# Multi-head attention with relative biases, a six-node attention graph, and normalisation

A Trainium2 kernel in raw Bass, and a series of changes to it. Each change is traced through the code, then its result is given.

The part under study, `graph`, runs 24 attention units of 32 steps each, with every engine walking its own instruction stream. For each unit PE multiplies bf16-split queries and keys twice. One pass works in `psM`, where vector reduces 64 pieces to row maxima in `mx`. The other works in the `psS` ring, widened by `psM` in the last unit, where scalar takes the exponentials. PE transposes the maxima through `psX`, a bank it also uses for projections, values and outputs; scalar empties that bank, and gpsimd splits the maxima and normalises the contexts. Counting semaphores such as `mx_ready`, `mx_done`, `mt_ready`, `mt_copied` and `pj_copied` order all of this, so each wait names an item by its count and holds only if both sides count the same items.

## The inputs

The reference program's inputs, by name, type and shape:

~~~text
L0_attn_x: float32 [4, 1024, 128]
L0_attn_mask: bool [4, 256]
L0_attn_W_qk: float32 [128, 1024]
L0_attn_W_v: float32 [128, 128]
L0_attn_W_out: float32 [128, 128]
L0_attn_b_out: float32 [128]
L0_attn_conv: float32 [8, 21]
L0_ffn_ew: float32 [6, 3]
L0_ffn_act_w: float32 [6]
L0_ffn_We: float32 [20, 128, 128]
L0_ffn_be: float32 [20, 128]
L0_ffn_Wq: float32 [6, 128, 128]
L0_ffn_Wk: float32 [6, 128, 128]
L0_ffn_Wv: float32 [6, 128, 128]
L0_ffn_Wo: float32 [6, 128, 128]
L0_ffn_ln_g: float32 [128]
L0_ffn_ln_b: float32 [128]
~~~

## The kernel

This version passes the check below. Parts that the changes do not touch are left out, as marked.

~~~python
from contextlib import ExitStack
import numpy as np
import concourse.bass as bass
from concourse import mybir
F32 = mybir.dt.float32
F32R = mybir.dt.float32r
BF16 = mybir.dt.bfloat16
ACT = mybir.ActivationFunctionType
ALU = mybir.AluOpType
AX = mybir.AxisListType
P = 128
BATCH, TOK, DIM = 4, 1024, 128
HEADS, QUAD, DV = 8, 4, 16
SLOT = 32
CHUNK = 512
NCHUNK = TOK // CHUNK
KB = TOK // P
BPC = CHUNK // P
DQK = 64
MAXPOS = 10
NREL = 2 * MAXPOS + 1
SCALE_A = DQK ** -0.5
KROWS_A = 96
MROW_A = DQK
WIN = 2 * P + MAXPOS
EPS_X = 1e-5
EPS_G = 1e-6
NE = 512
HALF_STEPS = NCHUNK * KB
PIECES = QUAD * KB
NODES = 6
UNITS = NODES * BATCH
SCALE_B = DV ** -0.5
TERMS = ((0, 0), (0, 1), (1, 0), (1, 1), (0, 2), (2, 0))
MROW_B = DV * len(TERMS)
KROWS_B = MROW_B + 3
UNIT_STEPS = 2 * HALF_STEPS
PAIRS = (UNITS - 4) // 2
WP_COLS = 2 * P + 2
WF_COLS = 2 * P + 1
# ... lines 41 to 59 left out
def chain(eng, sem, base):
    n = [0]
    def link(ins):
        n[0] += 1
        ins.then_inc(sem, 1)
        eng.wait_ge(sem, base + n[0])
    return link
def program(nc, x, w_qk, w_v, w_out, b_out, conv, conv_rev, ew, act_w, We, be, Wq, Wk, Wv, Wo, ln_g, ln_b,
            ident, exchange, out):
    def dram(name, shape):
        return nc.dram_tensor(name, shape, F32, kind="Internal").ap()
# ... lines 71 to 77 left out
    partd = nc.dram_tensor("partd", [P, 2, 3, TOK], BF16, kind="Internal").ap()
    x_rows = x.rearrange("b (t p) d -> b p t d", p=P)
    out_rows = out.rearrange("b (t p) d -> b p t d", p=P)
    with ExitStack() as ctx:
        def psum(name, n):
            return ctx.enter_context(nc.psum_tensor(name, [P, n], F32))
# ... lines 84 to 87 left out
        sid = ctx.enter_context(nc.sbuf_tensor("ident_sb", [P, P], F32))
        stored = ctx.enter_context(nc.semaphore("node_stored"))
        with nc.sbuf_tensor("tab_scores", [P, 2, HEADS, WIN], F32) as tabS, \
                nc.sbuf_tensor("tab_maxima", [P, 2, HEADS, WIN], F32R) as tabM:
# ... lines 92 to 97 left out
def allocators(nc, ctx):
    def sb(name, shape, dt=F32):
        return ctx.enter_context(nc.sbuf_tensor(name, shape, dt))
    def sem(name):
        return ctx.enter_context(nc.semaphore(name))
    return sb, sem
def prelude(nc, psM, psS, psX, sid, exchange, x_rows, conv, conv_rev, ew, act_w, We, be, Wq, Wk, Wv, Wo, ident,
            xnt, ext, wpd, wvd, wfd, tabS, tabM):
    EDGES, EDGE = edges(), We.shape[0]
# ... lines 107 to 145 left out
        def table(n):
            return tabS[:, n // HEADS, n % HEADS] if n < 2 * HEADS else tabM[:, n // HEADS - 2, n % HEADS]
# ... lines 148 to 310 left out
def score_ring(last):
    return 6 if last else 2
def score_bank(psS, psM, n, last):
    k = n % score_ring(last)
    return psS[k][:] if k < 2 else psM[k // 2 - 1][:, CHUNK * (k % 2):CHUNK * (k % 2) + CHUNK]
def denominators_turned(nc, dve, c32, den, g, ring, o_copied, den_step, steady):
    copied = known(dve, g + 1)
    dve.wait_ge(steady, 1)
    dve.wait_ge(o_copied, copied)
    nc.vector.transpose(den[:], c32[:, ring]).then_inc(den_step, 1)
def denominators_inverted(nc, dve, den, inv, wide, q, g, cn_done, den_step):
    turned, inverted = known(dve, 3 * g + 1), known(dve, 3 * g + 2)
    if not (isinstance(g, int) and g == 0):
        used = known(dve, g)
        dve.wait_ge(cn_done, used)
    dve.wait_ge(den_step, turned)
    nc.vector.reciprocal(inv[:], den[:].rearrange("p (k r) -> p k r", r=SLOT)[:, :, DV * (1 - q)]).then_inc(den_step, 1)
    dve.wait_ge(den_step, inverted)
    nc.vector.tensor_copy(wide[q][:, :, DV * q:DV * q + DV],
                          inv[:].unsqueeze(2).to_broadcast([P, CHUNK // SLOT, DV])).then_inc(den_step, 1)
def inverses_turned(nc, dve, rec, wide, q, g, rec_ready, den_step, steady):
    spread = known(dve, 3 * g + 3)
    dve.wait_ge(steady, 1)
    dve.wait_ge(den_step, spread)
    nc.vector.transpose(rec[:], wide[q][:].rearrange("p k r -> p (k r)")).then_inc(rec_ready, 1)
def first_attention(nc, psM, psS, psO, psX, sid, x_rows, w_qk, w_v, w_out, b_out, conv, xnt, x1d, node, tabS, tabM,
                    stored):
    with ExitStack() as ctx:
# ... lines 339 to 384 left out
        PJ = 8
        PJ_ORDER = [(qk, j, c) for j in range(2) for qk in range(2) for c in range(NCHUNK)]
        TWICE_STEP = {2: 0, 3: 1, 5: 4, 6: 5}
        Q_PJ = [n for n in range(PJ) if not PJ_ORDER[n][0]]
        V_STEP, MT_STEP, FIRST_M, M_STEPS = 4, 15, 4, 11
        FO = {0: 5, 1: 11}
        FT = {0: 8, 1: 14}
        def pieces_at(s):
            first, last = (min(max(0, n), M_STEPS) for n in (s - FIRST_M, s - FIRST_M + 1))
            return range(PIECES * first // M_STEPS, PIECES * last // M_STEPS)
        def pj_bank(n):
            return psM[n % 4 // 2][:, CHUNK * (n % 2):CHUNK * (n % 2) + CHUNK]
        with nc.Block() as block:
            @block.sync
            def _(sp):
# ... lines 400 to 406 left out
                for q in range(2):
                    for i in range(QUAD):
                        h = QUAD * q + i
                        sp.dma_start(wo[SLOT * i + DV * q:SLOT * i + DV * q + DV], w_out[h * DV:(h + 1) * DV, :]).then_inc(w_in, D16)
                def maxima(hh, q):
                    sp.wait_ge(mt_copied, hh + 1)
                    for k in range(2):
                        row = qlm[q][MROW_A + k:MROW_A + k + 1, :, :].bitcast(F32)
                        sp.dma_start(row.rearrange("o i (t n) -> o (i t) n", t=KB), mhl[:, k].bitcast(F32)).then_inc(mrow, D16)
                def x1_store(b, c):
                    f = NCHUNK * b + c
                    sp.wait_ge(x1_ready, f + 1)
                    sp.dma_start(x1d[one(f)].rearrange("o p t d -> (o p) t d"), x1[:]).then_inc(x1_out, D16)
# ... lines 420 to 456 left out
            def _(pe):
                def project(hh, q, n):
                    qk, j, c = PJ_ORDER[n]
                    if q == 0 and n == 0:
                        pe.wait_ge(xn_in, (hh // 2 + 1) * D16)
                    if n >= 4:
                        pe.wait_ge(pj_low, PJ * hh + n - 3)
                    elif n == 0 and not (isinstance(hh, int) and hh == 0):
                        pe.wait_ge(mx_done, PIECES * hh)
                    col = qk * HEADS * DQK + (QUAD * q + 2 * j) * DQK
                    pe.matmul(pj_bank(n), wqk[:, col:col + P], xnb[:, CHUNK * c:CHUNK * c + CHUNK],
                              start=True, stop=True).then_inc(pj_ready, 1)
                def values(hh, q):
                    for kb in range(KB):
                        ins = pe.matmul(psX[:, 64 * kb:64 * kb + 64], xnb[:, P * kb:P * kb + P],
                                        wv[:, 64 * q:64 * q + 64], start=True, stop=True)
                    ins.then_inc(v_ready, 1)
                def maxima(hh, q, p):
                    i, qb = p // KB, p % KB
                    if p < 2:
                        pe.wait_ge(pj_low, PJ * hh + PJ - 2 + 2 * p)
                    if p % (2 * KB) == 0:
                        pe.wait_ge(q_twice, 4 * hh + 2 * (p // (2 * KB) + 1))
                    if not (isinstance(hh, int) and hh == 0 and p < 2):
                        pe.wait_ge(mx_done, PIECES * hh + p - 1)
                    for kc in range(NCHUNK):
                        s, lo, hi, at = side(qb, kc)
                        ins = pe.matmul(psM[p % 2][:, CHUNK * kc:CHUNK * kc + CHUNK], qhh[q][:, i, P * qb:P * qb + P],
                                        khl[q][:, i, CHUNK * kc:CHUNK * kc + CHUNK], start=True, stop=hi == 0)
                        if hi:
                            ins = pe.matmul(psM[p % 2][:, CHUNK * kc + lo:CHUNK * kc + hi], idr[:],
                                            tabM[:, s, QUAD * q + i, at:at + hi - lo], start=False, stop=True)
                    ins.then_inc(mx_ready, 1)
                def turn_maxima(hh):
                    pe.wait_ge(mx_final, hh + 1)
                    pe.transpose(psX[0:PIECES, 0:P], mx[:], sid[:]).then_inc(mt_ready, 1)
                def scores(hh, q, s, i, last):
                    n, ring = QUAD * s + i, score_ring(last)
# ... lines 495 to 501 left out
                    elif n == 2:
                        pe.wait_ge(mx_done, PIECES * (hh + 1))
                    kb, qc = s % KB, s // KB
                    if s < KB and i == 0:
# ... lines 506 to 526 left out
                def output(b, c):
                    pe.wait_ge(cn_done, 2 * NCHUNK * b + NCHUNK + c + 1)
                    for t in range(BPC):
                        ins = pe.matmul(psX[:, P * t:P * t + P], cn[:, 1, c, P * t:P * t + P], wo[:],
                                        start=True, stop=True)
                    ins.then_inc(fo_ready, 1)
# ... lines 533 to 612 left out
                def values(hh, q):
                    act.wait_ge(v_ready, hh + 1)
                    act.activation(vs[q][:, :, :, DV * q:DV * q + DV], psX[:].rearrange("p (k i d) -> p k i d", k=KB, i=QUAD),
                                   ACT.Identity).then_inc(v_copied, 1)
                def root(b, c):
                    act.wait_ge(ve_ready, NCHUNK * b + c + 1)
                    act.activation(sd[:], mv[:, :, 1], ACT.Sqrt).then_inc(sd_ready, 1)
# ... lines 620 to 625 left out
                def context_copy(g, ring):
                    act.wait_ge(pv_done, KB * (g + 1))
                    if not (isinstance(g, int) and g < 2):
                        act.wait_ge(cn_done, g - 1)
                    act.activation(c32[:, ring], psO[:], ACT.Identity).then_inc(o_copied, 1)
# ... lines 631 to 673 left out
            def _(dve):
                def low(hh, q, n):
# ... lines 676 to 683 left out
                    ins.then_inc(pj_low, 1)
                def maxima(hh, p):
                    dve.wait_ge(mx_ready, PIECES * hh + p + 1)
                    if p == 0 and not (isinstance(hh, int) and hh == 0):
                        dve.wait_ge(mx_final, hh)
                    nc.vector.tensor_reduce(mx2[:, p], psM[p % 2][:].rearrange("p (c n) -> p c n", c=NCHUNK), AX.X,
                                            ALU.max).then_inc(mx_done, 1)
                def maxima_final(hh, q):
                    dve.wait_ge(mx_done, PIECES * (hh + 1))
                    nc.vector.tensor_tensor(mx3[:], mx2[:], cm[:, QUAD * q:QUAD * q + QUAD].rearrange(
                        "p i t c -> p (i t) c"), ALU.add).then_inc(mx_biased, 1)
# ... lines 695 to 698 left out
                def turned_maxima(hh):
                    dve.wait_ge(mt_ready, hh + 1)
                    if not (isinstance(hh, int) and hh == 0):
                        dve.wait_ge(mrow, 2 * hh * D16)
                    nc.vector.tensor_copy(mhl[:, 0], psX[0:PIECES, 0:P]).then_inc(mt_high, 1)
                    dve.wait_ge(mt_high, hh + 1)
                    nc.vector.tensor_tensor(mhl[:, 1], psX[0:PIECES, 0:P], mhl[:, 0].bitcast(F32),
                                            ALU.subtract).then_inc(mt_copied, 1)
# ... lines 707 to 792 left out
            def _(pool):
                def normalise(hh, q, c):
                    g = NCHUNK * hh + c
                    pool.wait_ge(rec_ready, g + 1)
                    if not (isinstance(hh, int) and hh < 2):
                        pool.wait_ge(fo_ready, hh - q - NCHUNK + c + 1)
                    if not q:
                        nc.gpsimd.tensor_tensor(cn[:, 0, c], c32[:, c], rec[:], ALU.mult).then_inc(cn_done, 1)
                        return
                    nc.gpsimd.tensor_tensor(cn[:, 1, c], c32[:, c], rec[:], ALU.mult).then_inc(cn_alone, 1)
                    pool.wait_ge(cn_alone, hh + c)
                    nc.gpsimd.tensor_tensor(cn[:, 1, c], cn[:, 1, c], cn[:, 0, c], ALU.add).then_inc(cn_done, 1)
                def again(hh, q, kb):
                    start = isinstance(hh, int) and hh == 0
# ... lines 807 to 812 left out
                    cols = slice(P * kb, P * kb + P)
                    nc.gpsimd.tensor_scalar(khm[0:DQK, :, cols], khl[q][0:DQK, :, cols].bitcast(F32), 0.0, None, ALU.add
                                            ).then_inc(k_again, 1)
                def half(hh, q, first, last):
                    if not (first and q == 0):
                        normalise(hh - 1, 1 - q, 1)
                    if not last:
                        for kb in range(2):
                            again(hh + 1, 1 - q, kb)
                    normalise(hh, q, 0)
                    if not last:
                        for kb in range(2, KB):
                            again(hh + 1, 1 - q, kb)
                for q in range(2):
                    nc.gpsimd.memset(qlm[q][DQK:KROWS_A].bitcast(F32), 0.0)
                nc.gpsimd.memset(khm[DQK:KROWS_A].bitcast(F32), 0.0).then_inc(padded, 1)
                pool.wait_ge(padded, 1)
                nc.gpsimd.memset(khm[MROW_A:MROW_A + 2].bitcast(F32), -1.0).then_inc(padded, 1)
                for kb in range(KB):
                    again(0, 0, kb)
# ... lines 833 to 838 left out
                half(2 * BATCH - 1, 1, False, True)
                normalise(2 * BATCH - 1, 1, 1)
def known(eng, value):
    return value if isinstance(value, int) else eng.snap(eng.to_reg(value))
def one(i):
    return slice(i, i + 1) if isinstance(i, int) else bass.ds(i, 1)
def graph(nc, psM, psS, psO, psX, sid, wpd, wvd, wfd, node, partd, stored):
    with ExitStack() as ctx:
# ... lines 847 to 855 left out
        wp, wv, wf = sb("wp", [P, WP_COLS]), sb("wv_b", [P, P]), sb("wf", [P, WF_COLS])
        mx = sb("mx_b", [P, 2 * PIECES])
        m32, mrest = sb("m32_b", [PIECES, P]), sb("mrest", [PIECES, P])
        mpart = sb("mpart", [PIECES, 3, P], BF16)
        c32, rec = sb("c32_b", [P, 2, CHUNK]), sb("rec_b", [P, CHUNK])
        den, inv = sb("den_b", [P, CHUNK]), sb("inv_b", [P, CHUNK // SLOT])
# ... lines 862 to 866 left out
        p_in, v_in, f_in = sem("b_p_in"), sem("b_v_in"), sem("b_f_in")
        pj_ready, pj_copied, split_done, rest_done = (
            sem("b_pj_ready"), sem("b_pj_copied"), sem("b_split_done"), sem("b_rest_done"))
        spilled = sem("b_spilled")
        stacked = [sem("b_stacked0"), sem("b_stacked1")]
        v_ready, v_copied = sem("b_v_ready"), sem("b_v_copied")
        mx_ready, mx_done = sem("b_mx_ready"), sem("b_mx_done")
        mt_ready, mt_copied, mp_step, mp_done = sem("b_mt_ready"), sem("b_mt_copied"), sem("b_mp_step"), sem("b_mp_done")
        mrow = [sem("b_mrow0"), sem("b_mrow1")]
        s_ready, exp_done, pv_done = sem("b_s_ready"), sem("b_exp_done"), sem("b_pv_done")
        cn_alone = sem("b_cn_alone")
        o_copied, den_step, rec_ready, cn_done = sem("b_o_copied"), sem("b_den_step"), sem("b_rec_ready"), sem("b_cn_done")
        fin_ready, fin_copied = sem("b_fin_ready"), sem("b_fin_copied")
        PJ = 2 * NCHUNK
        NS = QUAD * UNIT_STEPS
        NM = 2 * PIECES
        NG = 2 * NCHUNK
        STACK = 2 * len(TERMS) * D16
        PER_STEP = NM // UNIT_STEPS
        PJ_STEP = {10: 0, 12: 1, 14: 2, 16: 3}
        V_STEP = {6: 0, 8: 1}
        MT1_STEP, FIN1_STEP, MT0_STEP, FIN0_STEP = 1, 5, 18, 29
        AHEAD = PIECES + 4
        MT_FIRST = (23, 13)
        GROUP_STEP = {KB * g + 1: g for g in range(NG)}
        def is_first(u):
            return isinstance(u, int) and u == 0
        def pieces_at(u, s, look):
            if is_first(u):
                return ([(0, p) for p in range(AHEAD, NM)] + [(1, p) for p in range(NM)])[3 * s:3 * s + 3]
            return [(u + 1, p) for p in range(PER_STEP * s, PER_STEP * (s + 1))] if look >= 1 else []
        def is_mt(u, s, q):
            return s == (MT_FIRST[q] if is_first(u) else (MT0_STEP, MT1_STEP)[q])
        def split(eng, vec, w, n):
            qk, c = n // NCHUNK, n % NCHUNK
            cols = slice(CHUNK * c, CHUNK * c + CHUNK)
            eng.wait_ge(pj_copied, PJ * w + n + 1)
            if not (is_first(w) and n == 0):
                eng.wait_ge(split_done, PJ * w + n)
            vec.tensor_tensor(part[:, qk, 1, cols], full[:, qk, cols], part[:, qk, 0, cols], ALU.subtract)
            vec.tensor_tensor(rest[:], full[:, qk, cols], part[:, qk, 0, cols], ALU.subtract).then_inc(rest_done, 1)
            eng.wait_ge(rest_done, PJ * w + n + 1)
            vec.tensor_tensor(part[:, qk, 2, cols], rest[:], part[:, qk, 1, cols], ALU.subtract).then_inc(split_done, 1)
        with nc.Block() as block:
            @block.sync
            def _(sp):
                def row(t, i):
                    return t[one(i)].rearrange("o p n -> (o p) n")
                def at(value):
                    return known(sp, value)
                def load_projection(w):
                    used, there = at(PJ * w), at(NCHUNK * D16 * (w + 1))
                    c, query_at = at(w // BATCH), at(w)
                    key_at = at(w % BATCH + w // (5 * BATCH) * BATCH)
                    if not is_first(w):
                        sp.wait_ge(pj_copied, used)
                    sp.wait_ge(stored, there)
                    sp.dma_start(wp[:], row(wpd, c)).then_inc(p_in, D16)
# ... lines 925 to 940 left out
                def spill(w):
                    sp.wait_ge(split_done, PJ * (w + 1))
                    sp.dma_start(partd, part[:]).then_inc(spilled, D16)
# ... lines 944 to 967 left out
                def unit(u, par, look):
                    if look >= 1:
                        stack(u + 1, 1 - par, 1)
                    if look >= 2:
                        load_projection(u + 2)
                    if look >= 1:
                        load_values(u + 1)
                    maxima_rows(u, par, 1)
                    if not is_first(u):
                        store(u - 1, 1)
                    load_residual(u)
                    if look >= 2:
                        spill(u + 2)
                        stack(u + 2, par, 0)
                    if look >= 1:
                        maxima_rows(u + 1, 1 - par, 0)
                    store(u, 0)
# ... lines 985 to 1003 left out
            def _(pe):
                def project(w, n):
                    qk, c = n // NCHUNK, n % NCHUNK
                    if n == 0:
                        pe.wait_ge(p_in, 3 * D16 * (w + 1))
                    pe.matmul(psX[:], wp[:, P * qk:P * qk + P], (xq, xk)[qk][:, CHUNK * c:CHUNK * c + CHUNK],
                              start=True, stop=True).then_inc(pj_ready, 1)
                def values(w, n):
                    if n == 0:
                        pe.wait_ge(v_in, 2 * D16 * (w + 1))
                    for t in range(BPC):
                        kb = BPC * n + t
                        ins = pe.matmul(psX[:, P * t:P * t + P], xv[:, P * kb:P * kb + P], wv[:],
                                        start=True, stop=True)
                    ins.then_inc(v_ready, 1)
                def maxima(w, par, p):
                    h, qb = p // KB, p % KB
                    if p % PIECES == 0:
                        pe.wait_ge(stacked[p // PIECES], STACK * (w + 1))
                    if not (is_first(w) and p < 2):
                        pe.wait_ge(mx_done, NM * w + p - 1)
                    for kc in range(NCHUNK):
                        ins = pe.matmul(psM[p % 2][:, CHUNK * kc:CHUNK * kc + CHUNK],
                                        qs[par][0:MROW_B, h, P * qb:P * qb + P],
                                        ks[par][0:MROW_B, h, CHUNK * kc:CHUNK * kc + CHUNK], start=True, stop=True)
                    ins.then_inc(mx_ready, 1)
                def turn_maxima(w, q):
                    pe.wait_ge(mx_done, NM * w + PIECES * (q + 1))
                    pe.transpose(psX[0:PIECES, 0:P], mx[:, PIECES * q:PIECES * q + PIECES], sid[:]).then_inc(mt_ready, 1)
                def scores(u, par, s, i, last):
                    n, ring = QUAD * s + i, score_ring(last)
# ... lines 1035 to 1040 left out
                    elif n == 2:
                        pe.wait_ge(mx_done, NM * (u + 1))
                    h, qc, kb = QUAD * (s // HALF_STEPS) + i, s // KB % NCHUNK, s % KB
                    pe.matmul(score_bank(psS, psM, n, last), ks[par][0:KROWS_B, h, P * kb:P * kb + P],
                              qs[par][0:KROWS_B, h, CHUNK * qc:CHUNK * qc + CHUNK],
                              start=True, stop=True).then_inc(s_ready, 1)
                def contexts(u, par, s):
# ... lines 1048 to 1051 left out
                    if kb == 0 and not (is_first(u) and g == 0):
                        pe.wait_ge(o_copied, NG * u + g)
                    for i in range(QUAD):
                        ins = pe.matmul(psO[SLOT * i:SLOT * i + SLOT, :], vs[par][:, kb, QUAD * (s // HALF_STEPS) + i],
                                        pt[:, s % 2, i], start=kb == 0, stop=kb == KB - 1)
                    ins.then_inc(pv_done, 1)
                def output(u, c):
                    pe.wait_ge(f_in, 2 * D16 * (u + 1))
                    pe.wait_ge(cn_done, NG * u + NCHUNK + c + 1)
                    pe.matmul(psX[:], wf[:, 0:P], xf[:, CHUNK * c:CHUNK * c + CHUNK], start=True, stop=False)
                    pe.matmul(psX[:], wf[:, P:2 * P], cn[:, 1, c], start=False, stop=True).then_inc(fin_ready, 1)
                def unit(u, par, look):
                    for s in range(UNIT_STEPS):
                        scores(u, par, s, 0, look == 0)
                        scores(u, par, s, 1, look == 0)
                        for w, p in pieces_at(u, s, look)[:2]:
                            maxima(w, 0 if is_first(w) else 1 - par, p)
                        if is_mt(u, s, 1):
                            if is_first(u):
                                pe.wait_ge(pj_copied, PJ * 2 + 2)
                            else:
                                pe.wait_ge(fin_copied, NCHUNK * u - 1)
                            turn_maxima(u, 1)
                        if s == FIN1_STEP and not is_first(u):
                            pe.wait_ge(mt_copied, 2 * (u + 1))
                            output(u - 1, 1)
                        if s in V_STEP and look >= 1:
                            if V_STEP[s]:
                                pe.wait_ge(v_copied, 2 * (u + 1) + 1)
                            elif is_first(u):
                                pe.wait_ge(mt_copied, 1)
                            else:
                                pe.wait_ge(fin_copied, NCHUNK * u)
                            values(u + 1, V_STEP[s])
                        if s in PJ_STEP and look >= 2:
                            if PJ_STEP[s]:
                                pe.wait_ge(pj_copied, PJ * (u + 2) + PJ_STEP[s])
                                if is_first(u) and PJ_STEP[s] == 2:
                                    pe.wait_ge(mt_copied, 2)
                            else:
                                pe.wait_ge(v_copied, 2 * (u + 2))
                            project(u + 2, PJ_STEP[s])
                        if is_mt(u, s, 0) and look >= 1:
                            if look >= 2:
                                pe.wait_ge(pj_copied, PJ * (u + 3))
                            else:
                                pe.wait_ge(v_copied, 2 * (u + 2))
                            turn_maxima(u + 1, 0)
                        if s == FIN0_STEP:
                            if look >= 1:
                                pe.wait_ge(mt_copied, 2 * (u + 1) + 1)
                            else:
                                pe.wait_ge(fin_copied, NCHUNK * u)
                            output(u, 0)
                        scores(u, par, s, 2, look == 0)
                        scores(u, par, s, 3, look == 0)
                        if s:
                            contexts(u, par, s - 1)
                        elif not is_first(u):
                            contexts(u - 1, 1 - par, UNIT_STEPS - 1)
                        for w, p in pieces_at(u, s, look)[2:]:
                            maxima(w, 0 if is_first(w) else 1 - par, p)
                for n in range(PJ):
                    if n:
                        pe.wait_ge(pj_copied, n)
                    project(0, n)
                for n in range(2):
                    if n:
                        pe.wait_ge(v_copied, n)
                    else:
                        pe.wait_ge(pj_copied, PJ)
                    values(0, n)
                for p in range(AHEAD):
                    maxima(0, 0, p)
                    n = p // 4
                    if p % 4 == 3 and n < PJ:
                        if n:
                            pe.wait_ge(pj_copied, PJ + n)
                        else:
                            pe.wait_ge(v_copied, 2)
                        project(1, n)
                    if p == PIECES + 1:
                        pe.wait_ge(pj_copied, 2 * PJ)
                        turn_maxima(0, 0)
                pe.wait_ge(minus, 1)
                unit(0, 0, 2)
                with pe.Fori(0, PAIRS) as i:
                    unit(2 * i + 1, 1, 2)
                    unit(2 * i + 2, 0, 2)
                unit(UNITS - 3, 1, 2)
                unit(UNITS - 2, 0, 1)
                unit(UNITS - 1, 1, 0)
                contexts(UNITS - 1, 1, UNIT_STEPS - 1)
                pe.wait_ge(fin_copied, NCHUNK * UNITS - 1)
                output(UNITS - 1, 1)
            @block.scalar
            def _(act):
                def project(w, n):
                    qk, c = n // NCHUNK, n % NCHUNK
                    cols = slice(CHUNK * c, CHUNK * c + CHUNK)
                    act.wait_ge(pj_ready, PJ * w + n + 1)
                    if n == 0 and not is_first(w):
                        act.wait_ge(stacked[1], STACK * w)
                    act.activation(full[:, qk, cols], psX[:], ACT.Identity, bias=wp[:, 2 * P + qk:2 * P + qk + 1])
                def high(n):
                    qk, c = n // NCHUNK, n % NCHUNK
                    cols = slice(CHUNK * c, CHUNK * c + CHUNK)
                    act.activation(part[:, qk, 0, cols], psX[:], ACT.Identity,
                                   bias=wp[:, 2 * P + qk:2 * P + qk + 1]).then_inc(pj_copied, 1)
                def values(w, par, n):
                    act.wait_ge(v_ready, 2 * w + n + 1)
                    for q in range(2):
                        heads = slice(QUAD * q, QUAD * q + QUAD)
                        ins = act.activation(vs[par][:, BPC * n:BPC * n + BPC, heads, DV * q:DV * q + DV],
                                             psX[:].rearrange("p (k h d) -> p k h d", k=BPC, h=HEADS)[:, :, heads],
                                             ACT.Identity)
                    ins.then_inc(v_copied, 1)
                def turned_maxima(w, q):
                    act.wait_ge(mt_ready, 2 * w + q + 1)
                    if q:
                        act.wait_ge(mrow[0], 3 * D16 * (w + 1))
                    elif not is_first(w):
                        act.wait_ge(mrow[1], 3 * D16 * w)
                    act.activation(m32[:], psX[0:PIECES, 0:P], ACT.Identity)
                    act.activation(mpart[:, 0], psX[0:PIECES, 0:P], ACT.Identity).then_inc(mt_copied, 1)
                def output(u, c):
                    act.wait_ge(fin_ready, NCHUNK * u + c + 1)
                    if not is_first(u):
                        act.wait_ge(stored, D16 * (NCHUNK * (u - 1 + BATCH) + c + 1))
                    act.activation(nt[:, c], psX[:], ACT.Identity, bias=wf[:, 2 * P:2 * P + 1]).then_inc(fin_copied, 1)
                def context_copy(u, g):
                    act.wait_ge(pv_done, UNIT_STEPS * u + KB * (g + 1))
                    if not (is_first(u) and g < 2):
                        act.wait_ge(cn_done, NG * u + g - 1)
                    act.activation(c32[:, g % 2], psO[:], ACT.Identity).then_inc(o_copied, 1)
                def unit(u, par, look):
                    for s in range(UNIT_STEPS):
                        if not (is_first(u) and s < 2):
                            act.wait_ge(pv_done, UNIT_STEPS * u + s - 1)
                        for i in range(QUAD):
                            n = QUAD * s + i
                            act.wait_ge(s_ready, NS * u + n + 1)
                            act.activation(pt[:, s % 2, i], score_bank(psS, psM, n, look == 0), ACT.Exp, scale=SCALE_B
                                           ).then_inc(exp_done, 1)
                            if i == 1 and s in GROUP_STEP and not (is_first(u) and s == 1):
                                if s == 1:
                                    context_copy(u - 1, NG - 1)
                                else:
                                    context_copy(u, GROUP_STEP[s] - 1)
                            if i == QUAD - 1:
                                if is_mt(u, s, 1):
                                    turned_maxima(u, 1)
                                if is_mt(u, s, 0) and look >= 1:
                                    turned_maxima(u + 1, 0)
                                if s == FIN1_STEP and not is_first(u):
                                    output(u - 1, 1)
                                if s in V_STEP and look >= 1:
                                    values(u + 1, 1 - par, V_STEP[s])
                                if s in PJ_STEP and look >= 2:
                                    project(u + 2, PJ_STEP[s])
                                if s == FIN0_STEP:
                                    output(u, 0)
                            if i == 1 and s - 1 in PJ_STEP and look >= 2:
                                high(PJ_STEP[s - 1])
                for n in range(PJ):
                    project(0, n)
                    high(n)
                act.wait_ge(ones, 1)
                for n in range(2):
                    values(0, 0, n)
                for n in range(PJ):
# ... lines 1223 to 1225 left out
                unit(0, 0, 2)
                with act.Fori(0, PAIRS) as i:
                    unit(2 * i + 1, 1, 2)
                    unit(2 * i + 2, 0, 2)
                unit(UNITS - 3, 1, 2)
                unit(UNITS - 2, 0, 1)
                unit(UNITS - 1, 1, 0)
                context_copy(UNITS - 1, NG - 1)
                output(UNITS - 1, 1)
            @block.vector
            def _(dve):
                def maxima(w, p):
                    dve.wait_ge(mx_ready, NM * w + p + 1)
                    if p % PIECES == 0 and not is_first(w):
                        dve.wait_ge(mt_ready, 2 * w - 1 + p // PIECES)
                    nc.vector.tensor_reduce(mx[:, p:p + 1], psM[p % 2][:], AX.X, ALU.max).then_inc(mx_done, 1)
                def unit(u, par, look):
                    for s in range(UNIT_STEPS):
                        for w, p in pieces_at(u, s, look)[:2]:
                            maxima(w, p)
                        n = s // KB - 1
                        g = NG * u + n
                        if s % KB == 1 and not (is_first(u) and s == 1):
                            denominators_turned(nc, dve, c32, den, g, n % 2, o_copied, den_step, ones)
                        if s % KB == 2 and not (is_first(u) and s == 2):
                            denominators_inverted(nc, dve, den, inv, wide, n // 2 % 2, g, cn_done, den_step)
                        if s % KB == 3 and not (is_first(u) and s == 3):
                            inverses_turned(nc, dve, rec, wide, n // 2 % 2, g, rec_ready, den_step, ones)
                        for w, p in pieces_at(u, s, look)[2:]:
                            maxima(w, p)
                for i in range(2):
                    nc.vector.memset(wide[i][:], 0.0)
                    for q in range(2):
                        ins = nc.vector.memset(vs[i][:, :, QUAD * q:QUAD * q + QUAD, DV * (1 - q):DV * (2 - q)], 1.0)
                ins.then_inc(ones, 1)
                for n in range(PJ):
                    split(dve, nc.vector, 0, n)
                for i in range(2):
                    ins = nc.vector.memset(ks[i][MROW_B:P], -1.0)
                ins.then_inc(minus, 1)
                for p in range(AHEAD):
                    maxima(0, p)
                unit(0, 0, 2)
                with dve.Fori(0, PAIRS) as i:
                    unit(2 * i + 1, 1, 2)
                    unit(2 * i + 2, 0, 2)
                unit(UNITS - 3, 1, 2)
                unit(UNITS - 2, 0, 1)
                unit(UNITS - 1, 1, 0)
                g = NG * UNITS - 1
                denominators_turned(nc, dve, c32, den, g, 1, o_copied, den_step, ones)
                denominators_inverted(nc, dve, den, inv, wide, 1, g, cn_done, den_step)
                inverses_turned(nc, dve, rec, wide, 1, g, rec_ready, den_step, ones)
            @block.gpsimd
            def _(pool):
                def split_maxima(w, q):
                    pool.wait_ge(mt_copied, 2 * w + q + 1)
                    nc.gpsimd.tensor_tensor(mpart[:, 1], m32[:], mpart[:, 0], ALU.subtract)
                    nc.gpsimd.tensor_tensor(mrest[:], m32[:], mpart[:, 0], ALU.subtract).then_inc(mp_step, 1)
                    pool.wait_ge(mp_step, 2 * w + q + 1)
                    nc.gpsimd.tensor_tensor(mpart[:, 2], mrest[:], mpart[:, 1], ALU.subtract).then_inc(mp_done, 1)
                def normalise(u, g):
                    pool.wait_ge(rec_ready, NG * u + g + 1)
                    if not is_first(u):
                        pool.wait_ge(fin_ready, NCHUNK * (u - 1) + g % 2 + 1)
                    c = g % 2
                    if g < 2:
                        nc.gpsimd.tensor_tensor(cn[:, 0, c], c32[:, c], rec[:], ALU.mult).then_inc(cn_done, 1)
                        return
                    nc.gpsimd.tensor_tensor(cn[:, 1, c], c32[:, c], rec[:], ALU.mult).then_inc(cn_alone, 1)
                    pool.wait_ge(cn_alone, NCHUNK * u + c + 1)
                    nc.gpsimd.tensor_tensor(cn[:, 1, c], cn[:, 1, c], cn[:, 0, c], ALU.add).then_inc(cn_done, 1)
                def unit(u, look):
                    normalise(u - 1, NG - 1)
                    split_maxima(u, 1)
                    if look >= 2:
                        split(pool, nc.gpsimd, u + 2, 0)
                    normalise(u, 0)
                    if look >= 2:
                        for n in range(1, PJ):
                            split(pool, nc.gpsimd, u + 2, n)
                    normalise(u, 1)
                    if look >= 1:
                        split_maxima(u + 1, 0)
                    normalise(u, 2)
                for n in range(PJ):
                    split(pool, nc.gpsimd, 1, n)
                split_maxima(0, 0)
                split(pool, nc.gpsimd, 2, 0)
                normalise(0, 0)
                split(pool, nc.gpsimd, 2, 1)
                split_maxima(0, 1)
                split(pool, nc.gpsimd, 2, 2)
                split(pool, nc.gpsimd, 2, 3)
                normalise(0, 1)
                split_maxima(1, 0)
                normalise(0, 2)
                with pool.Fori(0, PAIRS) as i:
                    unit(2 * i + 1, 2)
                    unit(2 * i + 2, 2)
                unit(UNITS - 3, 2)
                unit(UNITS - 2, 1)
                unit(UNITS - 1, 0)
                normalise(UNITS - 1, NG - 1)
def finish(nc, psM, sid, node, x1d, ln_g, ln_b, out_rows):
    with ExitStack() as ctx:
        sb, sem = allocators(nc, ctx)
        nin = sb("nin", [P, 2, TOK])
        x1 = sb("x1_c", [P, BATCH, KB, DIM])
        gb = sb("gb", [P, 2, DIM])
        yn = sb("yn", [P, 2, KB, DIM])
        yb = sb("yb", [P, BATCH, KB, DIM])
        yo = sb("yo", [P, 2, KB, DIM])
        stats = sb("stats_c", [P, KB, 6])
        mv = sb("mv_c", [P, KB, 2])
# ... lines 1341 to 1346 left out
        LINKS = 3
        with nc.Block() as block:
# ... lines 1349 to 1372 left out
            def _(act):
                for b in range(BATCH):
                    act.wait_ge(ve_ready, b + 1)
                    act.activation(sd[:], mv[:, :, 1], ACT.Sqrt).then_inc(sd_ready, 1)
            @block.vector
            def _(dve):
                for b in range(BATCH):
# ... lines 1380 to 1397 left out
                    dve.wait_ge(scaled, b + 1)
            @block.gpsimd
            def _(pool):
                def each(k):
                    return gb[:, k].unsqueeze(1).to_broadcast([P, KB, DIM])
                def based_on(b):
                    pool.wait_ge(x_in[b], NCHUNK * D16)
                    nc.gpsimd.tensor_tensor(yb[:, b], x1[:, b], each(1), ALU.add).then_inc(based, 1)
                pool.wait_ge(gb_in, 2 * D16)
                based_on(0)
                for b in range(BATCH):
                    if b + 1 < BATCH:
                        based_on(b + 1)
                    pool.wait_ge(scaled, b + 1)
                    nc.gpsimd.tensor_tensor(yn[:, b % 2], yn[:, b % 2], each(0), ALU.mult).then_inc(gained, 1)
                    pool.wait_ge(gained, b + 1)
                    pool.wait_ge(based, b + 1)
                    if b >= 2:
                        pool.wait_ge(y_out, (b - 1) * D16)
                    nc.gpsimd.tensor_tensor(yo[:, b % 2], yn[:, b % 2], yb[:, b], ALU.add).then_inc(y_ready, 1)
_IN = ("L0_attn_x", "L0_attn_W_qk", "L0_attn_W_v", "L0_attn_W_out", "L0_attn_b_out", "L0_attn_conv", "conv_reversed",
       "L0_ffn_ew", "L0_ffn_act_w", "L0_ffn_We", "L0_ffn_be", "L0_ffn_Wq", "L0_ffn_Wk", "L0_ffn_Wv", "L0_ffn_Wo",
       "L0_ffn_ln_g", "L0_ffn_ln_b", "identity", "exchange")
def kernel(**inputs):
# ... lines 1422 to 1429 left out
    for name in _IN:
        arrays[f"in_{name}"] = given[name]
        args.append(nc.dram_tensor(f"in_{name}", given[name].shape, F32, kind="ExternalInput").ap())
    out = nc.dram_tensor("out_0", (BATCH, TOK, DIM), F32, kind="ExternalOutput").ap()
# ... lines 1434 to 1436 left out
~~~

## The check

Each version is built for the chip and then run in the instruction-level simulator with its race detector on. The run must end, and the outputs must be finite and agree with the reference within bounds. A version can fail by a data race (a PSUM bank conflict among them), a semaphore race, a deadlock, NaN or inf, wrong values, a read of memory that it has not written, or a refusal by the build. The simulator fills memory that was never written with NaN and refuses most reads of bytes that still belong to an earlier tile.

## Change 1, to the kernel above

~~~diff
--- before.py
+++ after.py
@@ -1199,9 +1199,9 @@
                                 else:
                                     context_copy(u, GROUP_STEP[s] - 1)
                             if i == QUAD - 1:
-                                if is_mt(u, s, 1):
+                                if s == MT1_STEP:
                                     turned_maxima(u, 1)
-                                if is_mt(u, s, 0) and look >= 1:
+                                if s == MT0_STEP and look >= 1:
                                     turned_maxima(u + 1, 0)
                                 if s == FIN1_STEP and not is_first(u):
                                     output(u - 1, 1)
@@ -1241,8 +1241,9 @@
                     nc.vector.tensor_reduce(mx[:, p:p + 1], psM[p % 2][:], AX.X, ALU.max).then_inc(mx_done, 1)
                 def unit(u, par, look):
                     for s in range(UNIT_STEPS):
-                        for w, p in pieces_at(u, s, look)[:2]:
-                            maxima(w, p)
+                        if look >= 1:
+                            for p in range(PER_STEP * s, PER_STEP * (s + 1)):
+                                maxima(u + 1, p)
                         n = s // KB - 1
                         g = NG * u + n
                         if s % KB == 1 and not (is_first(u) and s == 1):
@@ -1251,8 +1252,6 @@
                             denominators_inverted(nc, dve, den, inv, wide, n // 2 % 2, g, cn_done, den_step)
                         if s % KB == 3 and not (is_first(u) and s == 3):
                             inverses_turned(nc, dve, rec, wide, n // 2 % 2, g, rec_ready, den_step, ones)
-                        for w, p in pieces_at(u, s, look)[2:]:
-                            maxima(w, p)
                 for i in range(2):
                     nc.vector.memset(wide[i][:], 0.0)
                     for q in range(2):
~~~

The change gives scalar's `turned_maxima` the same steps in every unit and has vector reduce PER_STEP pieces of unit `u + 1` per step, ahead of the denominators. Two things are to be checked: whether `mt_ready` can reach `turned_maxima(0, 1)`'s count without needing a later `exp_done`, and whether vector reduces unit 0's pieces in the order PE's `maxima` writes them to `psM`.

Scalar now calls `turned_maxima(0, 1)` at step 1, after its eighth exponential, and waits there for `mt_ready` 2. PE still goes by `is_mt`, which puts `turn_maxima(0, 1)` at step 13, behind 54 scores. `score_ring(False)` is 2, so score 10 needs the bank that exponential 8, not yet issued, has to empty. This place is a fault, but scalar has to finish step 1 to meet it.

Vector's opening loop brings `mx_done` to 36. Its first piece inside `unit(0, 0, 2)` is now (1, 0), which waits for `mx_ready` 64 + 0 + 1 = 65. PE's list still starts at (0, 36). In step 0 PE writes pieces 36 and 37 against `mx_done` 35 and 36, issues scores 2 and 3, and then piece 38 asks for `mx_done` 37.

PE has raised `mx_ready` only to 38, so vector stays at 65 and reduces nothing; `mx_done` stays at 36, so PE stays at piece 38. Only four scores exist, so scalar stops at the fifth. The circle is closed.

Verdict: it deadlocks.

Result: the version deadlocked.

~~~text
DeadlockException: Deadlock detected!
simulate(): machine quiescent with 29 timeline(s) still parked — deadlock:
  core 0 I-12946: parked on SemWait { wait: SyncWait { sync_type: semaphore, id: 199, ant_name: Some("b_s_ready"), wait_mode: sem_ge_imm, wait_value: Some(5), wait_reg: None }, receive_overhead_ns: 8 }
  core 0 I-12948: parked on DeviceAcquire { device: Engine { engine: Activation, component: WAIT_STAGE }, role: OTHER, parts: DeviceParts { mask: 65535, mode: 0 } }
  core 0 I-12950: parked on DeviceAcquire { device: Engine { engine: Activation, component: WAIT_STAGE }, role: OTHER, parts: DeviceParts { mask: 65535, mode: 0 } }
  core 0 I-12952: parked on DeviceAcquire { device: Engine { engine: Activation, component: WAIT_STAGE }, role: OTHER, parts: DeviceParts { mask: 65535, mode: 0 } }
[cut]
~~~

## Change 2, to the kernel above

~~~diff
--- before.py
+++ after.py
@@ -1263,7 +1263,7 @@
                 for i in range(2):
                     ins = nc.vector.memset(ks[i][MROW_B:P], -1.0)
                 ins.then_inc(minus, 1)
-                for p in range(AHEAD):
+                for p in range(NM):
                     maxima(0, p)
                 unit(0, 0, 2)
                 with dve.Fori(0, PAIRS) as i:
@@ -1296,7 +1296,8 @@
                     pool.wait_ge(cn_alone, NCHUNK * u + c + 1)
                     nc.gpsimd.tensor_tensor(cn[:, 1, c], cn[:, 1, c], cn[:, 0, c], ALU.add).then_inc(cn_done, 1)
                 def unit(u, look):
-                    normalise(u - 1, NG - 1)
+                    if not is_first(u):
+                        normalise(u - 1, NG - 1)
                     split_maxima(u, 1)
                     if look >= 2:
                         split(pool, nc.gpsimd, u + 2, 0)
@@ -1311,15 +1312,7 @@
                 for n in range(PJ):
                     split(pool, nc.gpsimd, 1, n)
                 split_maxima(0, 0)
-                split(pool, nc.gpsimd, 2, 0)
-                normalise(0, 0)
-                split(pool, nc.gpsimd, 2, 1)
-                split_maxima(0, 1)
-                split(pool, nc.gpsimd, 2, 2)
-                split(pool, nc.gpsimd, 2, 3)
-                normalise(0, 1)
-                split_maxima(1, 0)
-                normalise(0, 2)
+                unit(0, 2)
                 with pool.Fori(0, PAIRS) as i:
                     unit(2 * i + 1, 2)
                     unit(2 * i + 2, 2)
~~~

The change extends vector's opening `maxima` loop to NM pieces and replaces gpsimd's written-out first unit with a call of `unit(0, 2)`. Two things are to be checked: whether vector reduces each piece PE writes to `psM` exactly once, keeping `mx_done` in step, and whether `split_maxima(0, 1)` ahead of `split` and `normalise(0, 0)` leaves no cycle of waits through `mt_copied`.

PE writes pieces 0 to 35 in its opening loop and takes 36 onward from `pieces_at`. Vector's opening loop now reduces all 64, in step with PE up to piece 63. Vector's `unit(0, 0, 2)` still takes its list from (0, 36), so pieces 36 to 63 are reduced again against `mx_ready` 37 to 64, all reached. At step 9 PE goes from piece 63 to (1, 0), which writes `psM[0]` after `pe.wait_ge(mx_done, NM * w + p - 1)`, here 63. The first reduces, 0 to 62, supply that count. Vector's repeats of even pieces also read `psM[0]`, and no wait orders them against this matmul. The Trainium skill, "PSUM — Partial Sum Buffer", states that such a write and read in one bank and quadrant collide.

On gpsimd, `split_maxima(0, 1)` needs `mt_copied` 2, raised at scalar's step 13. PE's transpose there asks for `pj_copied` 10, which scalar raises itself, and `context_copy(0, 0)` skips `cn_done`. No cycle forms; the unordered use of `psM[0]` decides.

Verdict: it fails with a data race.

Result: the version failed with a data race.

~~~text
PsumBankConflict: PSUM bank conflict (core 0): PE WRITE(ps_max0) and the earlier DVE READ(ps_max0) both use PSUM bank 0, partitions 0-31, and nothing orders them: the earlier instruction is DVE instruction #928 and engine PE is only synchronized with DVE instructions through #916. Two engines may not access one 2048-byte PSUM bank within the same 32-partition quadrant at the same time, reads included and whether or not their bytes overlap (here partitions 0-127 on DVE and 0-127 on PE): the bank is one single-ported RAM per partition and the hardware does not arbitrate. On trn2 the NEFF runs to completion and NRT reports TRAINIUM_NC_ERROR_TYPE_PSUM_COLLISION (NRT_EXEC_COMPLETED_WITH_ERR, code 1004), a colliding read can return corrupted data and a colliding Activation or DVE write is mostly dropped; measured for every pairing of a PE write, an Activation read or write and a DVE read or write in one block, clean across quadrants and across banks. Order the two with a semaphore wait, or put them on different banks. (neuron-cc's scheduler fences such pairs, in a pass concourse does not run; Tile serializes the accesses to each PSUM bank.)
[cut]
~~~

## Change 3, to the kernel above

~~~diff
--- before.py
+++ after.py
@@ -886,14 +886,13 @@
         PJ_STEP = {10: 0, 12: 1, 14: 2, 16: 3}
         V_STEP = {6: 0, 8: 1}
         MT1_STEP, FIN1_STEP, MT0_STEP, FIN0_STEP = 1, 5, 18, 29
-        AHEAD = PIECES + 4
         MT_FIRST = (23, 13)
         GROUP_STEP = {KB * g + 1: g for g in range(NG)}
         def is_first(u):
             return isinstance(u, int) and u == 0
         def pieces_at(u, s, look):
             if is_first(u):
-                return ([(0, p) for p in range(AHEAD, NM)] + [(1, p) for p in range(NM)])[3 * s:3 * s + 3]
+                return ([(0, p) for p in range(PIECES, NM)] + [(1, p) for p in range(NM)])[3 * s:3 * s + 3]
             return [(u + 1, p) for p in range(PER_STEP * s, PER_STEP * (s + 1))] if look >= 1 else []
         def is_mt(u, s, q):
             return s == (MT_FIRST[q] if is_first(u) else (MT0_STEP, MT1_STEP)[q])
@@ -1121,18 +1120,17 @@
                     else:
                         pe.wait_ge(pj_copied, PJ)
                     values(0, n)
-                for p in range(AHEAD):
+                for p in range(PIECES):
                     maxima(0, 0, p)
-                    n = p // 4
-                    if p % 4 == 3 and n < PJ:
+                    if p % PJ == PJ - 1 and p < PJ * PJ:
+                        n = p // PJ
                         if n:
                             pe.wait_ge(pj_copied, PJ + n)
                         else:
                             pe.wait_ge(v_copied, 2)
                         project(1, n)
-                    if p == PIECES + 1:
-                        pe.wait_ge(pj_copied, 2 * PJ)
-                        turn_maxima(0, 0)
+                pe.wait_ge(pj_copied, 2 * PJ)
+                turn_maxima(0, 0)
                 pe.wait_ge(minus, 1)
                 unit(0, 0, 2)
                 with pe.Fori(0, PAIRS) as i:
@@ -1263,7 +1261,7 @@
                 for i in range(2):
                     ins = nc.vector.memset(ks[i][MROW_B:P], -1.0)
                 ins.then_inc(minus, 1)
-                for p in range(AHEAD):
+                for p in range(PIECES):
                     maxima(0, p)
                 unit(0, 0, 2)
                 with dve.Fori(0, PAIRS) as i:
~~~

The change removes AHEAD, ends the opening `maxima` loops at PIECES, starts the first unit's list there, rewrites the condition that places `project(1, n)`, and moves `turn_maxima(0, 0)` after it. Two things are to be checked: whether PE and vector walk the same pieces once each, keeping `mx_ready` and `mx_done` aligned, and whether all PJ projections are issued with `psX` free at each write.

PE writes and vector reduces pieces 0 to 31 in the opening loops. Both then walk one list of 32 pieces of unit 0 and 64 of unit 1: 96 items, used up exactly by 32 steps of three, with equal `[:2]` and `[2:]` slices. Each piece thus meets its own `mx_ready` count, and `mx_done` p - 1 frees its `psM` tile. Piece 63 falls in step 10, ahead of `turn_maxima(0, 1)` at 13; (1, 31) falls in step 21, ahead of `turn_maxima(1, 0)` at 23. Vector's (1, 0) waits for `mt_ready` 1, and (1, 32), in step 21, for 2.

With PJ at 4, the condition holds at p = 3, 7, 11 and 15, giving n = 0 to 3. `project(1, 0)` waits for `v_copied` 2, so both value blocks have left `psX`. The others wait for `pj_copied` 4 + n, raised by `high` as it reads `psX`. `turn_maxima(0, 0)` follows `pj_copied` 8 and `mx_done` 32, which vector's opening loop supplies alone. `values(1, 0)` then waits for `mt_copied` 1.

Verdict: it passes the check.

Result: the version passed the check.

## Change 4, to the kernel above

~~~diff
--- before.py
+++ after.py
@@ -1130,9 +1130,8 @@
                         else:
                             pe.wait_ge(v_copied, 2)
                         project(1, n)
-                    if p == PIECES + 1:
-                        pe.wait_ge(pj_copied, 2 * PJ)
-                        turn_maxima(0, 0)
+                pe.wait_ge(pj_copied, 2 * PJ)
+                turn_maxima(0, 0)
                 pe.wait_ge(minus, 1)
                 unit(0, 0, 2)
                 with pe.Fori(0, PAIRS) as i:
~~~

The change moves PE's `turn_maxima(0, 0)` and its wait on `pj_copied` from inside the opening loop to just after all AHEAD pieces. Two things are to be checked: whether every wait met by the remaining `maxima(0, p)` pieces can be satisfied before `mt_ready` rises, and whether columns 0 to PIECES of `mx` and the `psX` bank are still safe to use at the later transpose.

Pieces 34 and 35 now precede the transpose. They wait for `mx_done` 33 and 34; `stacked[1]` is asked for only at piece 32, where `p % PIECES == 0`. Vector supplies those counts by reducing pieces 32 and 33 against `mx_ready` 33 and 34, which PE raised with the same pieces. Its `mt_ready` wait is guarded by `not is_first(w)` and is skipped for unit 0. At p = 35 n is 8, so no `project` is issued. Nothing on this stretch needs `mt_ready`.

The transpose waits for `mx_done` 32 and reads columns 0 to 31, while pieces 32 to 35 write columns 32 to 35. Column 0 is next written by (1, 0), which waits for `mt_ready` 2 - 1 + 0 = 1, raised by this transpose.

In `psX` the last write is `project(1, 3)` at p = 15. `pj_copied` 8 is raised by `high`, the second of scalar's two reads, and the Trainium skill's PSUM page calls that queue strict FIFO. The later pieces write only `psM`. The next `psX` write, `values(1, 0)` in step 6, waits for `mt_copied` 1.

Verdict: it passes the check.

Result: the version passed the check.
